# A change to a kernel

A Trainium2 kernel in Tile. Each change is traced through the code before it is run; then its result is given, and at the end why.

## The inputs

The reference program's inputs, by name, type and shape:

~~~text
x: float32 [16, 128, 256]
ctx_512: float32 [16, 128, 128]
itok_BxS2xS_0_7: int32 [16, 128, 128]
L0_attn_Wq: float32 [256, 256]
L0_attn_bq: float32 [256]
L0_attn_Wk: float32 [256, 256]
L0_attn_bk: float32 [256]
L0_attn_Wv: float32 [256, 256]
L0_attn_bv: float32 [256]
L0_attn_Wo: float32 [256, 256]
L0_attn_bo: float32 [256]
L0_xattn_proj_in: float32 [8, 512, 256]
L0_xattn_proj_out: float32 [8, 256, 512]
L0_ffn_weight: float32 [256, 256]
~~~

## The kernel

This version passes the check below.

~~~python
from contextlib import ExitStack
import concourse.bass as bass
import concourse.tile as tile
from concourse import mybir
from concourse.bass import ts
from concourse.masks import make_identity
from concourse._compat import with_exitstack
F32 = mybir.dt.float32
BF16 = mybir.dt.bfloat16
I32 = mybir.dt.int32
AF = mybir.ActivationFunctionType
ALU = mybir.AluOpType
AX = mybir.AxisListType
P = 128
MASKED = -1e30
TAKEN = -3e38
MAGIC = 12582912.0
def view(ap, offset, dims):
    return bass.AP(ap.tensor, ap.offset + offset, [ap.ap[0], *dims])
@with_exitstack
def decoder_kernel(ctx: ExitStack, tc: tile.TileContext, i: dict, out: bass.AP):
    nc = tc.nc
    NB, S, D = 16, 128, 256
    NH, DH, TOPK = 16, 16, 32
    E, DFF = 8, 512
    SIZES = (1, 1, 2, 2, 2, 2, 2, 2, 2)
    FIRST = [sum(SIZES[:t]) for t in range(len(SIZES))]
    NT = len(SIZES)
    TB = max(SIZES)
    T = TB * S
    DC = D // P
    FIRST_UNITS = DC * SIZES[0]
    FC = DFF // P
    HC = NH // DC
    HG = HC // 2
    NQ = S // 32
    SCALE = 1.0 / (DH ** 0.5)
    const = ctx.enter_context(tc.tile_pool(name="const", bufs=1))
    wts = ctx.enter_context(tc.tile_pool(name="wts", bufs=1))
    b1 = ctx.enter_context(tc.tile_pool(name="b1", bufs=1))
    b2 = ctx.enter_context(tc.tile_pool(name="b2", bufs=2))
    b3 = ctx.enter_context(tc.tile_pool(name="b3", bufs=3))
    b4 = ctx.enter_context(tc.tile_pool(name="b4", bufs=4))
    b5 = ctx.enter_context(tc.tile_pool(name="b5", bufs=5))
    PS = bass.MemoryType.PSUM
    ps = ctx.enter_context(tc.tile_pool(name="ps", bufs=4, space=PS))
    psh = ctx.enter_context(tc.tile_pool(name="psh", bufs=2, space=PS))
    pso = ctx.enter_context(tc.tile_pool(name="pso", bufs=2, space=PS))
    ctx.enter_context(tc.manual_schedule(engines={e.engine for e in (nc.tensor, nc.vector, nc.scalar, nc.gpsimd)}))
    def psum(name, dtype=F32):
        return ps.tile([P, 512], dtype, tag="ps", name=name)
    def early(t, name, pool):
        if t > 3:
            return psum(name)
        if pool is psh:
            return pool.tile([P, 2, T], F32, tag="ph", name=name).rearrange("p w s -> p (w s)")
        return pool.tile([P, 512], F32, tag="po", name=name)
    def load(t, q):
        n, toks = SIZES[t], slice(FIRST[t] * S, (FIRST[t] + SIZES[t]) * S)
        xT = b3.tile([P, DC, T], F32, tag="xT", name=f"xT{t}")
        q.dma_start(xT[:, :, : n * S], i["xT"][:, toks].rearrange("(c p) s -> p c s", p=P))
        x = b4.tile([P, TB, D], F32, tag="x", name=f"x{t}")
        nc.sync.dma_start(x[:, :n], i["x"][toks, :].rearrange("(b p) d -> p b d", p=P))
        return xT, x
    def load_gates(t):
        n, bs = SIZES[t], slice(FIRST[t], FIRST[t] + SIZES[t])
        w = b3.tile([P, TB, S], F32, tag="ctx", name=f"ctx{t}")
        nc.sync.dma_start(w[:, :n], i["ctx_512"][bs].rearrange("b k s -> k b s"))
        k = b3.tile([P, TB, S], I32, tag="tok", name=f"tok{t}")
        nc.sync.dma_start(k[:, :n], i["itok"][bs].rearrange("b k s -> k b s"))
        return w, k
    def weight(name, loads):
        w = wts.tile([P, DC, D], F32, tag=name, name=name)
        src = i[name].rearrange("(c p) o -> p c o", p=P)
        for q, cols in loads:
            q.dma_start(w[:, :, cols], src[:, :, cols])
        return w
    bq = const.tile([P, DC], F32, name="bq")
    bk = const.tile([P, DC], F32, name="bk")
    nc.scalar.dma_start(bq, i["bq"])
    nc.scalar.dma_start(bk, i["bk"])
    wqT = weight("WqT", [(nc.sync, ts(0, P))])
    wkT = weight("WkT", [(nc.scalar, ts(0, P))])
    nc.scalar.preload_act_table_set("natural_log_exp_and_others")
    loaded = load(0, nc.sync)
    for w, name in ((wqT, "WqT"), (wkT, "WkT")):
        nc.sync.dma_start(w[:, :, ts(1, P)], i[name].rearrange("(c p) o -> p c o", p=P)[:, :, ts(1, P)])
    wvT = weight("WvT", [(nc.sync, slice(0, D))])
    next_loaded = load(1, nc.sync)
    bo = const.tile([P, D], F32, name="bo")
    nc.sync.dma_start(bo, i["bo"].partition_broadcast(P))
    third_loaded = load(2, nc.sync)
    bv = const.tile([P, DC], F32, name="bv")
    with nc.allow_non_contiguous_dma(reason="one row"):
        nc.sync.dma_start(bv, i["bv"].rearrange("(c p) -> p c", p=P))
    woT = weight("WoT", [(nc.sync, slice(0, D))])
    gates0 = load_gates(0)
    hada = wts.tile([P, P], F32, name="hada")
    wf = wts.tile([P, DC, D], F32, tag="Wf", name="Wf")
    w_in = wts.tile([P, E, DC, DFF], F32, name="w_in")
    w_out = wts.tile([P, E, FC, D], F32, name="w_out")
    def load_experts(es):
        for e in es:
            nc.sync.dma_start(w_in[:, e], i["w_in"][e].rearrange("(c p) d -> p c d", p=P))
            nc.sync.dma_start(w_out[:, e], i["w_out"][e].rearrange("(c p) d -> p c d", p=P))
    hm8 = const.tile([P, HC], F32, name="hm8")
    nc.gpsimd.memset(hm8, 1.0)
    for base, step in ((0, 1), (DH - 1, -1)):
        nc.gpsimd.affine_select(
            out=hm8, in_=hm8, compare_op=ALU.is_ge, fill=0.0, base=base, pattern=[[-DH * step, HC]],
            channel_multiplier=step,
        )
    hmask = const.tile([P, HG], F32, name="hmask")
    nc.gpsimd.tensor_tensor(hmask, hm8[:, :HG], hm8[:, HG:], ALU.add)
    cm4 = b2.tile([P, S], F32, tag="junk", name="cm4").rearrange("p (h k) -> p h k", h=HG)
    nc.gpsimd.memset(cm4, 0.0)
    nc.gpsimd.affine_select(
        out=cm4, in_=cm4, compare_op=ALU.is_ge, fill=MASKED, base=0, pattern=[[-32, HG], [-1, 32]], channel_multiplier=1
    )
    nc.gpsimd.affine_select(
        out=cm4, in_=cm4, compare_op=ALU.is_ge, fill=0.0, base=0, pattern=[[-32, HG], [0, 32]], channel_multiplier=1
    )
    cmask = const.tile([P, 32], F32, name="cmask")
    ident = const.tile([P, P], F32, name="ident")
    make_identity(nc, ident)
    ident16 = const.tile([P, P], BF16, name="ident16")
    nc.gpsimd.tensor_copy(ident16, ident)
    def buffers(shape, n, name):
        return [const.tile(shape, F32, name=f"{name}{k}") for k in range(n)]
    pTs = buffers([P, HC, S], 2, "pT")
    vms = buffers([P, NH, 32], 6, "vm")
    qblks = buffers([P, TB, NQ, HG, 32], 4, "qblk")
    def odd(vm):
        return view(vm, DH, [[64, 8], [1, 32]])
    zero = const.tile([P, 1], F32, name="zero")
    nc.vector.memset(zero, 0.0)
    for z in (qblks[0][:, 1], odd(vms[0]), qblks[1]):
        nc.vector.memset(z, 0.0)
    nc.vector.tensor_reduce(cmask, cm4.rearrange("p h k -> p k h"), AX.X, ALU.add)
    for z in (pTs[0],):
        nc.vector.memset(z, 0.0)
    for z in (odd(vms[1]), qblks[2], qblks[3]):
        nc.gpsimd.memset(z, 0.0)
    def zeros_later(zs):
        for z in zs:
            nc.scalar.copy(z, zero.unsqueeze(2).to_broadcast(list(z.shape)))
    ROW = 640
    PLACE = {(0, 3): 0, (0, 2): 128, (0, 0): 224, (0, 1): 256, (1, 1): 320, (1, 2): 384, (1, 0): 480, (1, 3): 512}
    BLOCKS = [(0, 0), (1, 0), (0, 1), (1, 1), (0, 2), (1, 2), (0, 3), (1, 3)]
    def keys(m):
        g, j = BLOCKS[m]
        return slice(PLACE[g, j], PLACE[g, j] + 32 * (j + 1))
    def norm(dst, src, name, eng=nc.gpsimd):
        n = src.shape[1]
        mv = b2.tile([P, TB, 2], F32, tag="mv", name=f"mv_{name}")
        for b in range(n):
            st = b2.tile([P, 6], F32, tag="st", name=f"st_{name}_{b}")
            nc.vector.bn_stats(st, src[:, b])
            nc.vector.bn_aggr(mv[:, b], st)
        var = b2.tile([P, TB], F32, tag="var", name=f"var_{name}")[:, :n]
        eng.tensor_scalar(var, mv[:, :n, 1], 1e-5, None, ALU.add)
        rstd = b2.tile([P, TB], F32, tag="rstd", name=f"rstd_{name}")[:, :n]
        nc.scalar.activation(rstd, var, AF.Ln)
        nc.scalar.activation(rstd, rstd, AF.Exp, scale=-0.5)
        yield
        eng.tensor_tensor(var, var, rstd, ALU.mult)
        eng.tensor_tensor(var, var, rstd, ALU.mult)
        eng.tensor_scalar(var, var, -0.5, 1.5, ALU.mult, ALU.add)
        eng.tensor_tensor(rstd, rstd, var, ALU.mult)
        for b in range(n):
            nc.vector.tensor_scalar(
                dst[:, b], src[:, b], mv[:, b, 0:1], rstd[:, b : b + 1], ALU.subtract, ALU.mult
            )
    def queries_keys(t, c, xT):
        n = SIZES[t]
        pps = [early(t, f"pqk{t}_{c}", psh).rearrange("p (w s) -> p w s", w=2)] * 2
        if (t, c) == (0, 0):
            pps = [pps[0], psum("pk").rearrange("p (w s) -> p w s", w=2)]
        for j, w in enumerate((wqT, wkT)):
            for cc in range(DC):
                nc.tensor.matmul(
                    pps[j][:, j, : n * S], w[:, cc, ts(c, P)], xT[:, cc, : n * S], start=cc == 0, stop=cc == DC - 1
                )
        kT = b5.tile([P, TB, S], F32, tag="kT", name=f"kT{t}_{c}")
        qblk = qblks[t] if n == 1 else qblks[(t * DC + c + 2) % len(qblks)]
        if n == 1:
            qblk = qblk[:, c : c + 1]
        ins = None
        if (t, c) == (0, 0):
            for h in range(HG):
                nc.vector.tensor_scalar(
                    qblk[:, 0, :, h], pps[0][:, 0, :S].rearrange("p (m q) -> p m q", q=32),
                    bq[:, c : c + 1], hmask[:, h : h + 1], ALU.add, ALU.mult,
                )
        else:
            qT = b2.tile([P, TB, S], F32, tag="qT", name=f"qT{t}_{c}")
            ins = nc.scalar.activation(
                qT[:, :n], pps[0][:, 0, : n * S].rearrange("p (b s) -> p b s", b=n), AF.Identity, bias=bq[:, c : c + 1]
            )
        ins = nc.scalar.activation(
            kT[:, :n], pps[1][:, 1, : n * S].rearrange("p (b s) -> p b s", b=n), AF.Identity, bias=bk[:, c : c + 1]
        )
        if (t, c) == (0, 1):
            for h in range(HG):
                src = qT[:, 0].rearrange("p (m q) -> p m q", q=32)
                if h % 2:
                    nc.scalar.activation(qblk[:, 0, :, h], src, AF.Copy, scale=hmask[:, h : h + 1])
                else:
                    ins = nc.gpsimd.tensor_scalar(qblk[:, 0, :, h], src, hmask[:, h : h + 1], None, ALU.mult)
        elif (t, c) != (0, 0):
            for h in range(HC):
                ins = nc.sync.dma_start(
                    qblk[ts(h, DH), :n, :, h % HG].rearrange("p b m q -> p (b m) q"),
                    qT[ts(h, DH), :n].rearrange("p b (m q) -> p (b m) q", q=32),
                )
        return qblk, kT, ins
    def values(t, xT, x):
        for b in range(SIZES[t]):
            pv = early(t, f"pv{t}_{b}", pso)
            for c in range(DC):
                nc.tensor.matmul(pv[:, :D], xT[:, c, ts(b, S)], wvT[:, c], start=c == 0, stop=c == DC - 1)
            ins = nc.scalar.copy(
                view(vms[(FIRST[t] + b) % len(vms)], 0, [[64, 8], [48, 2], [1, DH]]),
                pv[:, :D].rearrange("p (g h d) -> p g h d", g=8, h=2),
            )
    def residual(t):
        x = inputs[t][1]
        for b in range(SIZES[t]):
            nc.gpsimd.tensor_tensor(x[:, b], x[:, b], bo, ALU.add)
    def attn_scores(n, qblk, kT, b):
        halves = [psum(f"ps{g}_{n}") for g in range(2)]
        for j in (3, 2, 1, 0):
            for g in range(2):
                rows = ts(g, 64)
                at = PLACE[g, j] - 320 * g
                ins = nc.tensor.matmul(
                    halves[g][:, at : at + 32 * (j + 1)], qblk[rows, b, j].rearrange("p h q -> p (h q)"),
                    kT[rows, b, : 32 * (j + 1)], start=True, stop=True,
                )
        sc = b2.tile([P, ROW], F32, tag="sc", name=f"sc{n}")
        for g in range(2):
            nc.scalar.copy(sc[:, ts(g, 320)], halves[g][:, :320])
        for at, step, count, width in ((192, 256, 2, 2), (96, 256, 3, 1), (288, 0, 1, 1)):
            d = view(sc, at, [[step, count], [32, width], [1, 32]] if width > 1 else [[step, count], [1, 32]])
            m = cmask.unsqueeze(1).to_broadcast([P, count * width, 32])
            if width > 1:
                m = cmask.unsqueeze(1).unsqueeze(1).to_broadcast([P, count, width, 32])
            nc.gpsimd.tensor_tensor(d, d, m, ALU.add)
        return sc, ins
    weights = {}
    def attn_weights(n, sc):
        wk = b3.tile([P, ROW], F32, tag="wk", name=f"wk{n}")
        ex = b2.tile([P, ROW], F32, tag="ex", name=f"ex{n}")
        weights[n] = wk
        m8 = b2.tile([P, len(BLOCKS), TOPK], F32, tag="m8", name=f"m8{n}")
        nb = b2.tile([P, len(BLOCKS)], F32, tag="nb", name=f"nb{n}")
        z = b2.tile([P, len(BLOCKS)], F32, tag="z", name=f"z{n}")
        d8 = b2.tile([P, len(BLOCKS) - 2, TOPK], F32, tag="d8", name=f"d8{n}")
        def exponentials(ms):
            for m in ms:
                nc.scalar.activation(
                    ex[:, keys(m)], sc[:, keys(m)], AF.Exp, bias=nb[:, m : m + 1], scale=SCALE,
                    accum_out=z[:, m : m + 1] if m < 2 else None,
                )
        late = n == FIRST_UNITS
        for r in range(TOPK // 8):
            left = wk if r else sc
            for m in range(0 if r == 0 else 2, len(BLOCKS)):
                nc.vector.max(m8[:, m, ts(r, 8)], left[:, keys(m)])
            if r == 0:
                nc.vector.tensor_scalar(nb, m8[:, :, 0], -SCALE, None, ALU.mult)
            if r == TOPK // 8 - 1:
                (nc.gpsimd if n > 3 else nc.vector).tensor_tensor(
                    d8, m8[:, 2:], m8[:, 2:, 0:1].to_broadcast([P, len(BLOCKS) - 2, TOPK]), ALU.subtract
                )
                nc.scalar.activation(d8, d8, AF.Exp, scale=SCALE)
            yield
            if r == 1 + late:
                exponentials(range(4))
            if r == 2:
                exponentials(range(4, len(BLOCKS)))
            for m in range(2, len(BLOCKS)):
                nc.vector.match_replace(wk[:, keys(m)], m8[:, m, ts(r, 8)], left[:, keys(m)], TAKEN)
            yield
        nc.vector.tensor_reduce(z[:, 2:], d8, AX.X, ALU.add)
        rz = b2.tile([P, len(BLOCKS)], F32, tag="rz", name=f"rz{n}")
        nc.vector.reciprocal(rz, z)
        for cols in ([[256, 2], [1, 224]], [[1, 128]]):
            part = [view(a, 512 if len(cols) == 1 else 0, cols) for a in (wk, ex)]
            nc.vector.scalar_tensor_tensor(part[0], part[0], TAKEN, part[1], ALU.is_equal, ALU.mult)
        eng = nc.gpsimd if n > 1 else nc.vector
        for j, src in ((3, wk), (2, wk), (1, wk), (0, ex)):
            at, step, size = PLACE[0, j], PLACE[1, j] - PLACE[0, j], 32 * (j + 1)
            eng.tensor_tensor(
                view(wk, at, [[step, 2], [1, size]]), view(src, at, [[step, 2], [1, size]]),
                rz[:, 2 * j : 2 * j + 2].unsqueeze(2).to_broadcast([P, 2, size]), ALU.mult,
            )
        yield
    def attn_turn(n):
        p = weights.pop(n)
        big, mid = psum(f"pta{n}"), psum(f"ptb{n}")
        for k, at in enumerate((128, 384, 0, 512)):
            nc.tensor.transpose(big[:, ts(k, P)], p[:, at : at + P], ident)
        nc.tensor.transpose(mid[:, :P], p[:, 256 : 256 + P], ident)
        pT = pTs[n % len(pTs)]
        for rows, src, heads, q in (
            (96, big[0:96, 0:256], slice(0, 8), 64),
            (32, big[96:128, 0:256], slice(0, 8), 0),
            (128, big[:, 256:512], slice(0, 8), 96),
            (64, mid[0:64, :P], slice(0, 4), 32),
            (64, mid[64:128, :P], slice(4, 8), 32),
        ):
            nc.scalar.copy(pT[0:rows, heads, q : q + 32], src.rearrange("p (h q) -> p h q", q=32))
    def attn_apply(n, vm, oT, c, b):
        pT = pTs[n % len(pTs)]
        av = psum(f"pav{n}")
        for k in range(2):
            for g in range(4):
                h = 2 * g + k
                nc.tensor.matmul(
                    av[ts(g, 32), :S], vm[:, c * HC + h], pT[:, h], start=k == 0, stop=k == 1
                )
        nc.scalar.activation(oT[:, c, ts(b, S)], av[:, :S], AF.Identity, bias=bv[:, c : c + 1])
    def attn_end(t, oT, x):
        n = SIZES[t]
        r = b1.tile([P, TB, D], F32, tag="r", name=f"r1_{t}")
        py = psum(f"py{t}").rearrange("p (b d) -> p b d", b=TB)
        for b in range(n):
            for c in range(DC):
                nc.tensor.matmul(py[:, b], oT[:, c, ts(b, S)], woT[:, c], start=c == 0, stop=c == DC - 1)
        yield
        nc.vector.tensor_tensor(r[:, :n], py[:, :n], x[:, :n], ALU.add)
        x1 = b2.tile([P, TB, D], F32, tag="x1", name=f"x1_{t}")
        yield from norm(x1[:, :n], r[:, :n], f"a{t}", nc.vector)
        yield
        todo.append((t, x1, transposed(t, x1)))
    def transposed(t, x1):
        n = SIZES[t]
        x1T = b2.tile([P, DC, T], F32, tag="x1T", name=f"x1T{t}")
        pt = psum(f"px1{t}").rearrange("p (c s) -> p c s", c=DC)
        for b in range(n):
            for c in range(DC):
                nc.tensor.transpose(pt[:, c, ts(b, S)], x1[:, b, ts(c, P)], ident)
        nc.scalar.copy(x1T[:, :, : n * S], pt[:, :, : n * S])
        return x1T
    gates = {}
    def token_gates(t):
        n, (w, tok) = SIZES[t], gate_inputs.pop(t)
        wt = b1.tile([P, 2, TB, S], F32, tag="wt", name=f"wt{t}")
        tf = wt[:, 1]
        nc.gpsimd.tensor_copy(tf[:, :n], tok[:, :n])
        yield
        yield
        pg = psum(f"pg{t}").rearrange("p (a b s) -> p a b s", a=2, b=TB)
        for b in range(n):
            nc.tensor.transpose(pg[:, 0, b], w[:, b], ident)
            nc.tensor.transpose(pg[:, 1, b], tf[:, b], ident)
        nc.scalar.copy(wt[:, :, :n], pg[:, :, :n])
        gates[t] = gate = b2.tile([P, TB, E], F32, tag="gate", name=f"gate{t}")
        yield
        yield
        for e in range(E):
            for b in range(n):
                junk = b2.tile([P, S], F32, tag="junk", name=f"junk{t}_{b}_{e}")
                nc.vector.scalar_tensor_tensor(
                    junk, wt[:, 1, b], float(e), wt[:, 0, b], ALU.is_equal, ALU.mult,
                    accum_out=gate[:, b, e : e + 1],
                )
            if e % 2:
                yield
    def experts(t, x1, x1T, acc):
        n = SIZES[t]
        up_cost, down_cost = 0.2 + 0.8 * n, 1.8
        def down(e, hT):
            part = b2.tile([P, TB, D], F32, tag="part", name=f"part{t}_{e}")
            for b in range(n):
                po = pso.tile([P, 512], F32, tag="po", name=f"po{t}_{e}_{b}")[:, :D]
                for f in range(FC):
                    nc.tensor.matmul(
                        po, hT[:, f, ts(b, S)], w_out[:, e, f], start=f == 0, stop=f == FC - 1
                    )
                if t == NT - 1:
                    nc.vector.scalar_tensor_tensor(
                        acc[:, b], po, gates[t][:, b, e : e + 1], (acc if e else x1)[:, b], ALU.mult, ALU.add
                    )
                else:
                    nc.scalar.activation(part[:, b], po, AF.Copy, scale=gates[t][:, b, e : e + 1])
                yield down_cost
            if t < NT - 1:
                sums.append(lambda: nc.gpsimd.tensor_tensor(
                    acc[:, :n], (acc if e else x1)[:, :n], part[:, :n], ALU.add
                ))
        waiting, sums = None, []
        for e in range(E):
            hT = b2.tile([P, FC, T], F32, tag="hT", name=f"hT{t}_{e}")
            for k in range(FC // 2):
                ph = psh.tile([P, 2, T], F32, tag="ph", name=f"ph{t}_{e}_{k}")
                for f in range(2):
                    for c in range(DC):
                        nc.tensor.matmul(
                            ph[:, f, : n * S], w_in[:, e, c, ts(2 * k + f, P)], x1T[:, c, : n * S],
                            start=c == 0, stop=c == DC - 1,
                        )
                ins = nc.scalar.activation(hT[:, ts(k, 2), : n * S], ph[:, :, : n * S], AF.Relu)
                if k == 1 and sums:
                    sums.pop(0)()
                yield up_cost
            if waiting:
                yield from down(*waiting)
            waiting = (e, hT)
        yield from down(*waiting)
        for add in sums:
            add()
    def cost(n):
        return E * (2 * (0.2 + 0.8 * n) + 1.8 * n)
    wfT = wts.tile([P, DC, D], BF16, name="wfT")
    wfs = wts.tile([P, D], F32, name="wfs")
    def ternary():
        for c in range(DC):
            s = b2.tile([P, 1], F32, tag="ws", name=f"ws{c}")
            nc.vector.tensor_reduce(s, wf[:, c], AX.X, ALU.add, apply_absolute_value=True)
            nc.vector.tensor_scalar(s, s, 1.0 / D, 1e-5, ALU.mult, ALU.max)
            rs = b2.tile([P, 1], F32, tag="wrs", name=f"wrs{c}")
            nc.vector.reciprocal(rs, s)
            up = b1.tile([P, D], F32, tag="t1", name=f"wup{c}")
            nc.vector.tensor_scalar(up, wf[:, c], rs, 0.5, ALU.mult, ALU.is_gt)
            lo = b1.tile([P, D], F32, tag="t2", name=f"wlo{c}")
            nc.vector.tensor_scalar(lo, wf[:, c], rs, -0.5, ALU.mult, ALU.is_lt)
            tern = b2.tile([P, D], BF16, tag="tern", name=f"tern{c}")
            nc.vector.tensor_tensor(tern, up, lo, ALU.subtract)
            yield
            pt = psum(f"pwf{c}", BF16)
            for k in range(DC):
                nc.tensor.transpose(pt[:, ts(k, P)], tern[:, ts(k, P)], ident16)
            nc.scalar.copy(wfT[:, :, ts(c, P)], pt[:, :D].rearrange("p (c s) -> p c s", c=DC))
            pw = psum(f"pws{c}")
            nc.tensor.matmul(pw[:, :P], s.to_broadcast([P, P]), ident, start=True, stop=True)
            nc.scalar.copy(wfs[:, ts(c, P)], pw[:, :P])
        yield
    def ffn(t, b0, n, acc, last, tiles):
        tag = f"{t}_{b0}"
        eng = nc.vector if last else nc.gpsimd
        def tmp(name, tg, dtype=F32):
            if name not in tiles:
                tiles[name] = b1.tile([P, TB, D], dtype, tag=tg, name=f"{name}{t}")
            return tiles[name][:, b0 : b0 + n]
        x2 = tmp("x2", "x2")
        yield from norm(x2, acc[:, b0 : b0 + n], f"e{tag}", eng)
        yield
        sd = tmp("sd", "t1")
        for c, op in enumerate((ALU.add, ALU.subtract)):
            eng.tensor_tensor(sd[:, :, ts(c, P)], x2[:, :, 0:P], x2[:, :, P:D], op)
        yield
        pt = psum(f"psd{tag}").rearrange("p (b d) -> p b d", b=TB)
        for b in range(n):
            for c in range(DC):
                nc.tensor.transpose(pt[:, b, ts(c, P)], sd[:, b, ts(c, P)], ident)
        sdT = tmp("sdT", "t2")
        nc.scalar.copy(sdT, pt[:, :n])
        yield
        px = psum(f"pxh{tag}").rearrange("p (b d) -> p b d", b=TB)
        for b in range(n):
            for c in range(DC):
                nc.tensor.matmul(px[:, b, ts(c, P)], sdT[:, b, ts(c, P)], hada, start=True, stop=True)
        xh = tmp("xh", "xh")
        nc.scalar.copy(xh, px[:, :n])
        yield
        s = b2.tile([P, TB], F32, tag="qs", name=f"qs{tag}")[:, :n]
        nc.vector.tensor_reduce(s, xh, AX.X, ALU.max, apply_absolute_value=True)
        nc.vector.tensor_scalar(s, s, 1e-5, 1.0 / 7.0, ALU.max, ALU.mult)
        rs = b2.tile([P, TB], F32, tag="qrs", name=f"qrs{tag}")[:, :n]
        nc.vector.reciprocal(rs, s)
        q = tmp("q", "t1")
        for b in range(n):
            nc.vector.tensor_scalar(q[:, b], xh[:, b], rs[:, b : b + 1], MAGIC, ALU.mult, ALU.add)
        nc.vector.tensor_scalar(q, q, MAGIC, 7.0, ALU.subtract, ALU.min)
        qi = tmp("qi", "qi", BF16)
        nc.vector.tensor_scalar(qi, q, -8.0, None, ALU.max)
        yield
        pq = psum(f"pq{tag}", BF16).rearrange("p (b d) -> p b d", b=TB)
        for b in range(n):
            for c in range(DC):
                nc.tensor.transpose(pq[:, b, ts(c, P)], qi[:, b, ts(c, P)], ident16)
        qT = tmp("qiT", "qiT", BF16)
        nc.scalar.copy(qT, pq[:, :n])
        yield
        pf = psum(f"pf{tag}").rearrange("p (b d) -> p b d", b=TB)
        y = tmp("y", "t2")
        for b in range(n):
            for c in range(DC):
                nc.tensor.matmul(pf[:, b], qT[:, b, ts(c, P)], wfT[:, c], start=c == 0, stop=c == DC - 1)
        yield
        for b in range(n):
            nc.vector.scalar_tensor_tensor(y[:, b], pf[:, b], s[:, b : b + 1], wfs, ALU.mult, ALU.mult)
        eng.tensor_tensor(x2, y, x2, ALU.add)
        yield
        yield from norm(y, x2, f"f{tag}", eng)
        toks = slice((FIRST[t] + b0) * S, (FIRST[t] + b0 + n) * S)
        nc.sync.dma_start(out[toks, :].rearrange("(b p) d -> p b d", p=P), y)
        yield
    units = [(t, c, b) for t in range(NT) for c in range(DC) for b in range(SIZES[t])]
    inputs, qk, outs, scores = {0: loaded, 1: next_loaded, 2: third_loaded}, {}, {}, {}
    gate_inputs = {0: gates0}
    small, todo = [], []
    projected = []
    def project(u):
        if u >= len(units) or units[u][:2] in projected:
            return
        t, c, _ = units[u]
        projected.append((t, c))
        *qk[t, c], ins = queries_keys(t, c, inputs[t][0])
        if c == 0 and 2 < t < NT - 1:
            inputs[t + 1] = load(t + 1, nc.sync)
        if (t, c) in ((2, 0), (3, 0)):
            with tc.issue_after(ins.ins):
                load_experts(range(3) if t == 2 else range(3, E))
                if t == 3:
                    nc.sync.dma_start(hada, i["hada"][0:P, 0:P])
                    nc.sync.dma_start(wf, i["Wf"].rearrange("(c p) o -> p c o", p=P))
        if (t, c) == (1, DC - 1):
            gate_inputs[1] = load_gates(1)
    def carry(t):
        if t < NT:
            values(t, *inputs[t])
            residual(t)
    def score(u):
        if u < len(units):
            t, c, b = units[u]
            scores[u], ins = attn_scores(u, *qk[t, c], b)
            return ins
    STEPS = 2 * (TOPK // 8) + 1
    LAST = [DC * sum(SIZES[: t + 1]) - 1 for t in range(NT)]
    plan = {}
    def at(step, fn, *args):
        plan.setdefault(step, []).append(lambda: fn(*args))
    def open_tile(t):
        outs[t] = b2.tile([P, DC, T], F32, tag="oT", name=f"oT{t}")
    def products(u):
        t, c, b = units[u]
        attn_apply(u, vms[(FIRST[t] + b) % len(vms)], outs[t], c, b)
    ending = {}
    def end(t):
        if t not in ending:
            ending[t] = attn_end(t, outs[t], inputs[t][1])
        next(ending[t], None)
    def begin_gates(t):
        small.append((t, token_gates(t)))
    def next_gates(t):
        if t < NT:
            gate_inputs[t] = load_gates(t)
    for u, (t, c, b) in enumerate(units):
        s, quick = STEPS * (u + 1), u < FIRST_UNITS
        if (c, b) == (0, 0):
            at(s - STEPS, open_tile, t)
        at(s + (0 if quick else 1), attn_turn, u)
        at(s + (2 if quick else 3), products, u)
        if u == LAST[t]:
            for k in (2, 3, 4, 4) if quick else (4, 6, 8, 9):
                at(s + k, end, t)
            at(s - 3 if quick else s - 5, begin_gates, t)
            at(s - 1, next_gates, t + 2)
    for u in range(len(units) - 1):
        at(STEPS * u + (5 if u == FIRST_UNITS else 1), score, u + 1)
    for step, u in ((3, 2), (5, 3), (7, 4), (STEPS + 3, 6), (2 * STEPS + 3, 8)):
        at(step, project, u)
    for step, t in ((3, 1), (7, 2), (2 * STEPS + 5, 3)):
        at(step, carry, t)
    for u in range(FIRST_UNITS + 1, len(units)):
        at(STEPS * u + 5, project, u + 6)
        if u + 6 < len(units) and units[u + 6][1:] == (0, 0):
            at(STEPS * u + 7, carry, units[u + 6][0])
    for step, zs in ((1, [odd(vms[2]), odd(vms[3])]), (6, [pTs[1], odd(vms[4]), odd(vms[5])])):
        at(step, zeros_later, zs)
    weights_of_last = ternary()
    for step in (40, 44, 48):
        at(step, next, weights_of_last)
    begin = [STEPS * (LAST[t] + 1) + (5, 14)[t] if t < 2 else STEPS * (LAST[t] + 1) + 10 for t in range(NT)]
    def attention():
        project(0)
        score(0)
        project(1)
        carry(0)
        inputs[3] = load(3, nc.sync)
        for u in range(len(units)):
            yield from attn_weights(u, scores.pop(u))
        for _ in range(begin[-1] - STEPS * len(units)):
            yield
    def rest():
        ready = None
        for t in range(NT):
            while not todo:
                yield None
            _, x1, x1T = todo.pop(0)
            while small and small[0][0] <= t:
                for _ in small.pop(0)[1]:
                    pass
            acc = b2.tile([P, TB, D], F32, tag="acc", name=f"acc{t}")
            for k, c in enumerate(experts(t, x1, x1T, acc)):
                if ready and k % (SIZES[t] + 1) == 1:
                    next(ready, None)
                yield c
            for _ in ready or ():
                pass
            if t < NT - 1:
                ready = ffn(t, 0, SIZES[t], acc, False, {})
        tiles = {}
        ends = [ffn(t, b, 1, acc, True, tiles) for b in range(SIZES[t])]
        while ends:
            for f in list(ends):
                if next(f, 0) == 0:
                    ends.remove(f)
        yield 0.0
    def pace(step):
        got = 0.0
        for t in range(NT - 1):
            part = min(max(step - begin[t], 0), begin[t + 1] - begin[t])
            got += cost(SIZES[t]) * part / (begin[t + 1] - begin[t])
        return got
    work = rest()
    done = 0.0
    for step, _ in enumerate(attention()):
        for fn in plan.get(step, ()):
            fn()
        if small and next(small[0][1], 0) == 0:
            small.pop(0)
        while done < pace(step):
            c = next(work)
            if c is None:
                break
            done += c
    for _ in work:
        pass
def kernel(**inputs):
    import numpy as np
    import concourse.bacc as bacc
    from concourse.bass_utils import run_bass_kernel_spmd
    a = {k: np.asarray(v) for k, v in inputs.items()}
    D, P_ = 256, 128
    x = a["x"].reshape(-1, D)
    h = np.array([[1.0]])
    while h.shape[0] < D:
        h = np.block([[h, h], [h, -h]])
    laid = {
        "x": x,
        "xT": x.T,
        "ctx_512": a["ctx_512"],
        "itok": a["itok_BxS2xS_0_7"],
        "WqT": a["L0_attn_Wq"].T,
        "WkT": a["L0_attn_Wk"].T,
        "WvT": a["L0_attn_Wv"].T,
        "WoT": a["L0_attn_Wo"].T,
        "bq": a["L0_attn_bq"].reshape(2, P_).T,
        "bk": a["L0_attn_bk"].reshape(2, P_).T,
        "bv": a["L0_attn_bv"],
        "bo": a["L0_attn_bo"],
        "w_in": a["L0_xattn_proj_in"].transpose(0, 2, 1),
        "w_out": a["L0_xattn_proj_out"].transpose(0, 2, 1),
        "Wf": a["L0_ffn_weight"],
        "hada": (h / np.sqrt(D)).astype(np.float32),
    }
    nc = bacc.Bacc("TRN2", target_bir_lowering=False, num_devices=1)
    arrays, args = {}, {}
    for name, v in laid.items():
        v = np.ascontiguousarray(v)
        arrays[f"in_{name}"] = v
        args[name] = nc.dram_tensor(f"in_{name}", v.shape, mybir.dt.from_np(v.dtype), kind="ExternalInput").ap()
    out = nc.dram_tensor("out_y", x.shape, F32, kind="ExternalOutput").ap()
    with tile.TileContext(nc) as tc:
        decoder_kernel(tc, args, out)
    r = run_bass_kernel_spmd(nc, [arrays], core_ids=[0])
    return r.results[0]["out_y"].reshape(a["x"].shape)
~~~

## The check

Each version is built for the chip and then run in the instruction-level simulator with its race detector on. The run must end, and the outputs must be finite and agree with the reference within bounds. A version can fail by a data race, a semaphore race, a deadlock, NaN or inf, wrong values, a read of memory that it has not written, or a refusal by the build. The simulator fills memory that was never written with NaN and refuses most reads of bytes that still belong to an earlier tile. Tile gives a tile its slot at its first write; tiles of one tag take their slots in the order in which the code first writes them, while other ready work may be reordered; a deadlock over slots is found when the kernel is built. The race detector takes semaphore waits and drains, with what follows from them, as order. Queue order serves between TensorE's matmuls and transposes, except in the row-tile case below; on another engine it does not order a compute instruction's write after an earlier compute instruction's read, whatever the distance. It also counts as data races, when nothing orders them, two engines on one PSUM bank and 32-partition quadrant, reads included; two matmuls from different row tiles of one tiling mode into one bank and quadrant; and two Pool instructions in which different Q7 cores both read or both write the same 16 partitions, the cores being counted from each operand's start partition. A wait on an engine's compute instruction covers its earlier compute instructions. Most reads of SBUF or PSUM bytes last written under another tensor's name are refused, padding included.

## Change 1, to the kernel above

~~~diff
--- before.py
+++ after.py
@@ -40,8 +40,6 @@
     b1 = ctx.enter_context(tc.tile_pool(name="b1", bufs=1))
     b2 = ctx.enter_context(tc.tile_pool(name="b2", bufs=2))
     b3 = ctx.enter_context(tc.tile_pool(name="b3", bufs=3))
-    b4 = ctx.enter_context(tc.tile_pool(name="b4", bufs=4))
-    b5 = ctx.enter_context(tc.tile_pool(name="b5", bufs=5))
     PS = bass.MemoryType.PSUM
     ps = ctx.enter_context(tc.tile_pool(name="ps", bufs=4, space=PS))
     psh = ctx.enter_context(tc.tile_pool(name="psh", bufs=2, space=PS))
@@ -59,7 +57,7 @@
         n, toks = SIZES[t], slice(FIRST[t] * S, (FIRST[t] + SIZES[t]) * S)
         xT = b3.tile([P, DC, T], F32, tag="xT", name=f"xT{t}")
         q.dma_start(xT[:, :, : n * S], i["xT"][:, toks].rearrange("(c p) s -> p c s", p=P))
-        x = b4.tile([P, TB, D], F32, tag="x", name=f"x{t}")
+        x = b3.tile([P, TB, D], F32, tag="x", name=f"x{t}")
         nc.sync.dma_start(x[:, :n], i["x"][toks, :].rearrange("(b p) d -> p b d", p=P))
         return xT, x
     def load_gates(t):
@@ -127,25 +125,27 @@
     nc.gpsimd.tensor_copy(ident16, ident)
     def buffers(shape, n, name):
         return [const.tile(shape, F32, name=f"{name}{k}") for k in range(n)]
+    kTs = buffers([P, TB, 2, S], 5, "kT")
     pTs = buffers([P, HC, S], 2, "pT")
-    vms = buffers([P, NH, 32], 6, "vm")
+    vms = buffers([P, NH // 2, 3 * DH], 6, "vm")
     qblks = buffers([P, TB, NQ, HG, 32], 4, "qblk")
     def odd(vm):
-        return view(vm, DH, [[64, 8], [1, 32]])
+        return vm[:, :, DH : 2 * DH]
     zero = const.tile([P, 1], F32, name="zero")
     nc.vector.memset(zero, 0.0)
-    for z in (qblks[0][:, 1], odd(vms[0]), qblks[1]):
+    for z in (kTs[0], kTs[1], qblks[0][:, 1], odd(vms[0])):
         nc.vector.memset(z, 0.0)
     nc.vector.tensor_reduce(cmask, cm4.rearrange("p h k -> p k h"), AX.X, ALU.add)
-    for z in (pTs[0],):
-        nc.vector.memset(z, 0.0)
-    for z in (odd(vms[1]), qblks[2], qblks[3]):
+    nc.vector.memset(pTs[0], 0.0)
+    for kT in kTs[2:4]:
+        nc.gpsimd.memset(kT, 0.0)
+    for z in (odd(vms[1]), qblks[1], qblks[2], qblks[3], kTs[4]):
         nc.gpsimd.memset(z, 0.0)
     def zeros_later(zs):
         for z in zs:
             nc.scalar.copy(z, zero.unsqueeze(2).to_broadcast(list(z.shape)))
     ROW = 640
-    PLACE = {(0, 3): 0, (0, 2): 128, (0, 0): 224, (0, 1): 256, (1, 1): 320, (1, 2): 384, (1, 0): 480, (1, 3): 512}
+    PLACE = {(0, 3): 0, (1, 3): 128, (0, 2): 256, (0, 0): 352, (1, 2): 384, (1, 0): 480, (0, 1): 512, (1, 1): 576}
     BLOCKS = [(0, 0), (1, 0), (0, 1), (1, 1), (0, 2), (1, 2), (0, 3), (1, 3)]
     def keys(m):
         g, j = BLOCKS[m]
@@ -181,7 +181,7 @@
                 nc.tensor.matmul(
                     pps[j][:, j, : n * S], w[:, cc, ts(c, P)], xT[:, cc, : n * S], start=cc == 0, stop=cc == DC - 1
                 )
-        kT = b5.tile([P, TB, S], F32, tag="kT", name=f"kT{t}_{c}")
+        kT = kTs[(t * DC + c) % len(kTs)]
         qblk = qblks[t] if n == 1 else qblks[(t * DC + c + 2) % len(qblks)]
         if n == 1:
             qblk = qblk[:, c : c + 1]
@@ -197,9 +197,12 @@
             ins = nc.scalar.activation(
                 qT[:, :n], pps[0][:, 0, : n * S].rearrange("p (b s) -> p b s", b=n), AF.Identity, bias=bq[:, c : c + 1]
             )
-        ins = nc.scalar.activation(
-            kT[:, :n], pps[1][:, 1, : n * S].rearrange("p (b s) -> p b s", b=n), AF.Identity, bias=bk[:, c : c + 1]
-        )
+        for g in range(2):
+            rows = ts(g, 64)
+            ins = nc.scalar.activation(
+                kT[rows, :n, g], pps[1][rows, 1, : n * S].rearrange("p (b s) -> p b s", b=n), AF.Identity,
+                bias=bk[rows, c : c + 1],
+            )
         if (t, c) == (0, 1):
             for h in range(HG):
                 src = qT[:, 0].rearrange("p (m q) -> p m q", q=32)
@@ -220,7 +223,7 @@
             for c in range(DC):
                 nc.tensor.matmul(pv[:, :D], xT[:, c, ts(b, S)], wvT[:, c], start=c == 0, stop=c == DC - 1)
             ins = nc.scalar.copy(
-                view(vms[(FIRST[t] + b) % len(vms)], 0, [[64, 8], [48, 2], [1, DH]]),
+                view(vms[(FIRST[t] + b) % len(vms)], 0, [[3 * DH, 8], [2 * DH, 2], [1, DH]]),
                 pv[:, :D].rearrange("p (g h d) -> p g h d", g=8, h=2),
             )
     def residual(t):
@@ -228,19 +231,17 @@
         for b in range(SIZES[t]):
             nc.gpsimd.tensor_tensor(x[:, b], x[:, b], bo, ALU.add)
     def attn_scores(n, qblk, kT, b):
-        halves = [psum(f"ps{g}_{n}") for g in range(2)]
-        for j in (3, 2, 1, 0):
-            for g in range(2):
-                rows = ts(g, 64)
-                at = PLACE[g, j] - 320 * g
-                ins = nc.tensor.matmul(
-                    halves[g][:, at : at + 32 * (j + 1)], qblk[rows, b, j].rearrange("p h q -> p (h q)"),
-                    kT[rows, b, : 32 * (j + 1)], start=True, stop=True,
-                )
+        parts = [psum(f"ps{k}_{n}") for k in range(2)]
+        for j in (3, 2, 0, 1):
+            at, step = PLACE[0, j] % 512, PLACE[1, j] - PLACE[0, j]
+            ins = nc.tensor.matmul(
+                view(parts[PLACE[0, j] // 512], at, [[step, 2], [1, 32 * (j + 1)]]),
+                qblk[:, b, j].rearrange("p h q -> p (h q)"), kT[:, b, :, : 32 * (j + 1)], start=True, stop=True,
+            )
         sc = b2.tile([P, ROW], F32, tag="sc", name=f"sc{n}")
-        for g in range(2):
-            nc.scalar.copy(sc[:, ts(g, 320)], halves[g][:, :320])
-        for at, step, count, width in ((192, 256, 2, 2), (96, 256, 3, 1), (288, 0, 1, 1)):
+        for k, cols in enumerate((slice(0, 512), slice(512, ROW))):
+            nc.scalar.copy(sc[:, cols], parts[k][:, : cols.stop - cols.start])
+        for at, step, count, width in ((320, 128, 2, 2), (96, 128, 2, 1), (544, 64, 2, 1)):
             d = view(sc, at, [[step, count], [32, width], [1, 32]] if width > 1 else [[step, count], [1, 32]])
             m = cmask.unsqueeze(1).to_broadcast([P, count * width, 32])
             if width > 1:
@@ -252,6 +253,7 @@
         wk = b3.tile([P, ROW], F32, tag="wk", name=f"wk{n}")
         ex = b2.tile([P, ROW], F32, tag="ex", name=f"ex{n}")
         weights[n] = wk
+        nc.gpsimd.memset(wk[:, keys(1)], 0.0)
         m8 = b2.tile([P, len(BLOCKS), TOPK], F32, tag="m8", name=f"m8{n}")
         nb = b2.tile([P, len(BLOCKS)], F32, tag="nb", name=f"nb{n}")
         z = b2.tile([P, len(BLOCKS)], F32, tag="z", name=f"z{n}")
@@ -285,9 +287,8 @@
         nc.vector.tensor_reduce(z[:, 2:], d8, AX.X, ALU.add)
         rz = b2.tile([P, len(BLOCKS)], F32, tag="rz", name=f"rz{n}")
         nc.vector.reciprocal(rz, z)
-        for cols in ([[256, 2], [1, 224]], [[1, 128]]):
-            part = [view(a, 512 if len(cols) == 1 else 0, cols) for a in (wk, ex)]
-            nc.vector.scalar_tensor_tensor(part[0], part[0], TAKEN, part[1], ALU.is_equal, ALU.mult)
+        for cols in (slice(0, PLACE[0, 0]), slice(PLACE[1, 2], ROW)):
+            nc.vector.scalar_tensor_tensor(wk[:, cols], wk[:, cols], TAKEN, ex[:, cols], ALU.is_equal, ALU.mult)
         eng = nc.gpsimd if n > 1 else nc.vector
         for j, src in ((3, wk), (2, wk), (1, wk), (0, ex)):
             at, step, size = PLACE[0, j], PLACE[1, j] - PLACE[0, j], 32 * (j + 1)
@@ -299,9 +300,9 @@
     def attn_turn(n):
         p = weights.pop(n)
         big, mid = psum(f"pta{n}"), psum(f"ptb{n}")
-        for k, at in enumerate((128, 384, 0, 512)):
+        for k, at in enumerate((256, 384, 0, 128)):
             nc.tensor.transpose(big[:, ts(k, P)], p[:, at : at + P], ident)
-        nc.tensor.transpose(mid[:, :P], p[:, 256 : 256 + P], ident)
+        nc.tensor.transpose(mid[:, :P], p[:, 512 : 512 + P], ident)
         pT = pTs[n % len(pTs)]
         for rows, src, heads, q in (
             (96, big[0:96, 0:256], slice(0, 8), 64),
@@ -318,7 +319,7 @@
             for g in range(4):
                 h = 2 * g + k
                 nc.tensor.matmul(
-                    av[ts(g, 32), :S], vm[:, c * HC + h], pT[:, h], start=k == 0, stop=k == 1
+                    av[ts(g, 32), :S], vm[:, c * HC // 2 + g, k * DH : (k + 2) * DH], pT[:, h], start=k == 0, stop=k == 1
                 )
         nc.scalar.activation(oT[:, c, ts(b, S)], av[:, :S], AF.Identity, bias=bv[:, c : c + 1])
     def attn_end(t, oT, x):
~~~

### Trace

1. The hunks in order.
- Pools `b4`, `b5` removed.
- Tag `x` moves from 4 slots to `b3`, 3 slots.
- Five const buffers `kTs` [P, 2, 2, 128]; `vms` become [P, 8, 48]; `odd` is `vm[:, :, 16:32]`; memsets redistributed.
- `PLACE` gets a new layout of the 640 columns.
- `kT` comes from `kTs[(t*2+c) % 5]` and is written by two activations on 64 rows each.
- The `values` copy uses steps 48 and 32.
- `attn_scores`: four matmuls with K=128 and strided PSUM outputs, new copies and mask views.
- New GpSimd memset of `wk[:, keys(1)]`.
- New ranges for the `is_equal` multiply.
- New transpose offsets.
- New `vm` slice in `attn_apply`.

2. SBUF space. Added: `kTs` 5×2048 bytes, replacing `kT` 5×1024, so +5120. Removed: one `x` slot, 2048, and `vms` 6×(2048−1536) = 3072. The net change is 0 bytes per partition.

3. Plan constants. `STEPS` = 9, `FIRST_UNITS` = 2, `LAST` = [1, 3, 7, 11, ...]. Units 0,1 are tile 0, units 2,3 tile 1, units 4..7 tile 2, units 8..11 tile 3. For tile 0, u=1 is quick, s = 18, so `end(0)` runs at steps 20, 21, 22, 22. The first call emits the `py` matmuls. The second, at step 21, emits `nc.vector.tensor_tensor(r[:, :n], py[:, :n], x[:, :n], ALU.add)`, the last reader of x0.

4. First writes of tag `x`. x0, x1, x2 are loaded at the top and fill the three slots. `attention()` then runs `inputs[3] = load(3, nc.sync)` before unit 0, and its `nc.sync.dma_start(x[:, :n], ...)` writes x3, the fourth tile. That write needs x0's slot, which is released only after the VectorE add of step 21. `xT` also has three slots, but xT0's last readers, `project(1)` and `carry(0)`, are issued before `load(3)`, so xT3 is free to go. x3 has no such early release.

5. Does the step-21 add depend on something that needs x3? `carry(3)` is planned at `2 * STEPS + 5` = 23, so `residual(3)` on GpSimd comes after step 21 and no compute read of x3 stands in front of the add. The remaining route is the sync DMA stream behind the x3 load.

6. Sync DMAs traced between `load(3)` and step 21.
- `project(2)` at step 3, (t,c) = (1,0), takes `elif (t, c) != (0, 0)` and issues eight `nc.sync.dma_start` into `qblks[1]` from tile qT1_0.
- `project(3)` at step 5, `project(4)` at step 7 and `project(6)` at step 12 do the same.
- `score(2)` is planned at `STEPS*1 + 1` = step 10 and reads `qblks[1]` on TensorE, so it needs those DMAs.
- `tc.manual_schedule` lists tensor, vector, scalar and gpsimd, so TensorE keeps the traced order and the `py0` matmuls of step 20 sit behind the matmuls of `score(2)`.
- If the x3 DMA holds its traced place on sync, the ring is: x3 load waits for the add, the add for `py0`, `py0` for `score(2)`, `score(2)` for the qblk DMAs, and those for the x3 load.

7. Can the ring be opened by reordering? `nc.sync` is not in the manual set, and ready work under other tags may be reordered, so the qblk DMAs may be placed ahead of the x3 load. The x3 load would then be placed after step 21's add is scheduled and before `residual(3)` at step 23. Step 6's ring is therefore not forced by the first slot alone. The later loads need the same test.

8. Later loads. `project` runs `load(t + 1)` when `c == 0 and 2 < t < NT - 1`.
- x4 is traced at step 21 (`project(8)`, entered in `plan` after `end(0)`). It needs x1's slot.
- x1's last reader is the second `end(1)`: u=3, s=36, step 42.
- `carry(4)` is planned at `STEPS*u + 7` with u+6 = 12, so u=6 and step 61, after 42.
- x5 is traced at step 59 and needs x2's slot. u=7 gives s=72 and the last read at step 78. `carry(5)` has u=10, step 97.
- In general x(t) is first read 19 steps after x(t−3) is released. Last trip: x5 is released at 9·20+6 = 186, and `carry(8)` has u+6 = 28, step 205.

No compute engine reads an `x` tile before its slot can be free, so three slots suffice by dataflow when the sync loads float.

9. Explicit edges on sync. `tc.issue_after(ins.ins)` ties the expert loads to the last qblk DMA of (2,0) and (3,0), not to an `x` load; `load(4)` lies outside that block. No edge puts a needed DMA behind x3 or x4.

10. Keys. Rows 0..63 are written only at `g=0` and rows 64..127 only at `g=1`. The opposite halves keep the memset zeros, and all five buffers are zeroed before first use. The K=128 product with `kT[:, b, g]` thus selects head group g. Reuse: pairs (t,c) number 0..17, modulo 5. Pair 5, (2,1)... `project(6)` is pair 5 at step 12 into `kTs[0]`, last read by `score(0)` at the start. In steady state `project(u+6)` writes pair k+3 while pair k is scored, within five buffers.

11. Score layout. j=3 writes 0..255, j=2 writes 256..351 and 384..479, j=0 writes 352..383 and 480..511, filling `parts[0]`. j=1 writes 0..127 of `parts[1]`. Each matmul has `start=True, stop=True`; the Trainium skill page "PSUM — Partial Sum Buffer" says that flag clears bits and keeps data, so earlier blocks survive. All matmuls are full-row, so no row-tile pair arises.

12. Masks. Diagonals lie at 96, 224 (j=3), 320, 448 (j=2), 352, 480 (j=0), 544, 608 (j=1). The views give 320, 352, 448, 480; 96, 224; 544, 608. All eight are hit once.

13. The `is_equal` ranges are 0..351 and 384..639. The second includes `keys(1)` = 480..511, which `match_replace` never writes; the new memset writes it first, `ex` there is written by `exponentials(range(4))`, and j=0 then overwrites it from `ex`. Columns 352..383 are written by the same j=0 step before the transposes. The memset is the first write of `wk{n}`, whose slot was held by `wk{n-3}`, read in `attn_turn` at step 9(n−2)+1, earlier than 9n.

14. Transposes. Offsets 256 and 384 give (g,2) in rows 0..95 and (g,0) in rows 96..127; 0 and 128 give (g,3); 512 gives (0,1) then (1,1). The unchanged copies expect exactly this.

15. Values. Per pair, the even head goes to 0..15, the odd to 32..47, zeros at 16..31. k=0 reads [even, 0], k=1 reads [0, odd], pair index 4c+g in 0..7.

16. Weighing. Layout, zeros, masks and space all close. The riskiest change is the x3 load into a three-slot tag, traced 21 steps before x0 is released, with qblk DMAs behind it on sync. It closes because `manual_schedule` omits sync, and `carry(3)` at step 23 follows the add at step 21. Should sync keep traced order, the build would report a deadlock. The forecast is a pass, with that deadlock the main alternative.

Verdict before the run: it passes the check (chance of passing: 66 in 100).

### Result

The version passed the check. It also gave the right result on a Trainium2 chip.

## Why change 1 passed

A near version read memory that it had not written, or went out of bounds:

~~~text
RuntimeError: Attempt to read data for sbuf tensor wk3_750 (id: 113) accessed memory that's potentially conflicting with
  - wk0_220 (line 253, id: 56)
~~~

From that version to this one:

~~~diff
--- before.py
+++ after.py
@@ -254,6 +254,5 @@
         ex = b2.tile([P, ROW], F32, tag="ex", name=f"ex{n}")
         weights[n] = wk
-        if n < 3:
-            nc.gpsimd.memset(view(wk, PLACE[0, 0], [[128, 2], [1, 32]]), 0.0)
+        nc.gpsimd.memset(wk[:, keys(1)], 0.0)
         m8 = b2.tile([P, len(BLOCKS), TOPK], F32, tag="m8", name=f"m8{n}")
         nb = b2.tile([P, len(BLOCKS)], F32, tag="nb", name=f"nb{n}")
@@ -289,5 +288,6 @@
         rz = b2.tile([P, len(BLOCKS)], F32, tag="rz", name=f"rz{n}")
         nc.vector.reciprocal(rz, z)
-        nc.vector.scalar_tensor_tensor(wk, wk, TAKEN, ex, ALU.is_equal, ALU.mult)
+        for cols in (slice(0, PLACE[0, 0]), slice(PLACE[1, 2], ROW)):
+            nc.vector.scalar_tensor_tensor(wk[:, cols], wk[:, cols], TAKEN, ex[:, cols], ALU.is_equal, ALU.mult)
         eng = nc.gpsimd if n > 1 else nc.vector
         for j, src in ((3, wk), (2, wk), (1, wk), (0, ex)):
~~~

The easiest break is in `attn_weights`. `match_replace` runs over `range(2, len(BLOCKS))`, so it never writes blocks 0 and 1 of `wk`, columns 352..383 and 480..511 under the new `PLACE`. Each unit takes a fresh `wk` tile from three slots. The rule comes from the check and the message: most reads of bytes last written under another tile's name are refused.

Two lines keep it. `slice(0, PLACE[0, 0])` and `slice(PLACE[1, 2], ROW)` make the `is_equal` multiply skip 352..383, which the `(0, ex)` step writes before the transposes. `nc.gpsimd.memset(wk[:, keys(1)], 0.0)` writes 480..511 for every unit before the second range reads it. The old kernel avoided both blocks through `[[256, 2], [1, 224]]`.

The near version zeroed both blocks only `if n < 3`, once per slot, and multiplied the whole row. In `wk3_750` those 64 columns still belonged to `wk0_220`, the pair the message names; the refused read is likely `scalar_tensor_tensor(wk, wk, TAKEN, ex, ...)`. The `(0, ex)` step overwrites those columns later, so the stale values would likely not reach the output; that version on a chip is not run.

The deadlock suspected over three `x` slots is absent: the build and the run ended.

The trace in hindsight. Step 13 decided it: it found that `match_replace` leaves 480..511 unwritten and that the memset writes it first. One figure there is false for two units: "at step 9(n−2)+1" holds from `wk5` on; for `wk3` and `wk4` the predecessors are quick units, turned at steps 9 and 18. Steps 7 and 16 rested on a guess that sync DMAs left out of `manual_schedule` may be reordered; that code is not printed. The result settles that three `x` slots give no deadlock, not by what means. Step 16 ranked the x3 load riskiest, while the near version broke at the `wk` read.

To carry over. When a column layout changes under a pool tile that is only partly filled, list for each widened read which columns were written under that tile's own name on every trip. A memset done once per slot does not cover the later tiles that reuse the slot.
